# A change to a kernel

A Trainium2 kernel in raw Bass for eight cores. Each change is traced through the code before it is run; then its result is given, and at the end why.

## The inputs

From the reference program:

~~~python
kernel_name = 'mk_seq_postln_d1_jaxref_r8_d8bcbc'
_drawn_inputs = setup_inputs
def setup_inputs(seed: int=0):
    np.random.seed(seed)
    _w = jnp.asarray
    def _L0_attn_setup():
        import jax, jax.numpy as jnp
        import numpy as np
        NUM_HEADS = 16
        key = jax.random.key(seed)
        ks = jax.random.split(key, 5)
        B, S, D = (2, 256, 128)
        q = jax.random.normal(ks[0], (B, S, D), dtype=jnp.float32)
        k = jax.random.normal(ks[1], (B, S, D), dtype=jnp.float32)
        v = jax.random.normal(ks[2], (B, S, D), dtype=jnp.float32)
        in_w = jax.random.normal(ks[3], (3 * D, D), dtype=jnp.float32) * 0.02
        qkv_bias = jnp.zeros((3 * D,), dtype=jnp.float32)
        out_w = jax.random.normal(ks[4], (D, D), dtype=jnp.float32) * 0.02
        out_b = jnp.zeros((D,), dtype=jnp.float32)
        return {'q': q, 'k': k, 'v': v, 'in_w': in_w, 'qkv_bias': qkv_bias, 'out_w': out_w, 'out_b': out_b}
    _L0_attn_in = _L0_attn_setup()
    def _L0_ffn_setup():
        import jax, jax.numpy as jnp
        import numpy as np
        DIM = 128
        HIDDEN = 384
        SCALE = 1.0 / 127.0
        def _dequant(w_int, dtype):
            return w_int.astype(dtype) * jnp.asarray(SCALE, dtype)
        key = jax.random.key(seed)
        k_x, k_g, k_u, k_d = jax.random.split(key, 4)
        x = jax.random.normal(k_x, (4, 256, DIM), dtype=jnp.float32)
        w_gate = jax.random.randint(k_g, (HIDDEN, DIM), -127, 128, dtype=jnp.int32)
        w_up = jax.random.randint(k_u, (HIDDEN, DIM), -127, 128, dtype=jnp.int32)
        w_down = jax.random.randint(k_d, (DIM, HIDDEN), -127, 128, dtype=jnp.int32)
        return {'x': x, 'w_gate': w_gate, 'w_up': w_up, 'w_down': w_down}
    _L0_ffn_in = _L0_ffn_setup()
    _d = {'L0_attn_q': _L0_attn_in['q'], 'L0_attn_k': _L0_attn_in['k'], 'L0_attn_v': _L0_attn_in['v'], 'L0_attn_in_w': _L0_attn_in['in_w'], 'L0_attn_qkv_bias': _L0_attn_in['qkv_bias'], 'L0_attn_out_w': _L0_attn_in['out_w'], 'L0_attn_out_b': _L0_attn_in['out_b'], 'L0_ffn_w_gate': _L0_ffn_in['w_gate'], 'L0_ffn_w_up': _L0_ffn_in['w_up'], 'L0_ffn_w_down': _L0_ffn_in['w_down']}
    _x0 = _d['L0_attn_q']
    _d['L0_attn_q'] = jax.random.normal(jax.random.fold_in(jax.random.key(seed), 1), (8, 512, 128), dtype=_x0.dtype)
    del _x0
    return _d
def setup_inputs(seed=0):
    import zlib
    import numpy as np
    out = dict(_drawn_inputs(seed))
    spreads = {'L0_attn_qkv_bias': (0.0, 0.1), 'L0_attn_out_b': (0.0, 0.1)}
    factors = {'L0_attn_in_w': 8.0}
    for name, (base, spread) in spreads.items():
        noise = np.random.default_rng([zlib.crc32(name.encode()), seed]).standard_normal(out[name].shape)
        drawn = base * np.exp(spread * noise) if base else spread * noise
        out[name] = jnp.asarray(drawn.astype(out[name].dtype))
    for name, factor in factors.items():
        out[name] = (out[name] * factor).astype(out[name].dtype)
    return out
~~~

## The kernel

This version passes the check below. Parts that the changes do not touch are left out, as marked.

~~~python
from contextlib import ExitStack
import numpy as np
import concourse.bass as bass
from concourse import mybir
from concourse.bass_utils import run_bass_kernel_spmd
ALU = mybir.AluOpType
ACT = mybir.ActivationFunctionType
AX = mybir.AxisListType
F32 = mybir.dt.float32
BF16 = mybir.dt.bfloat16
I32 = mybir.dt.int32
NCORES = 8
P = 128
S = 512
D = 128
H = 16
HD = D // H
HID = 384
C = HID // P
J = 4
G = H // J
HALVES = 2
HALF = S // HALVES
NT = HALF // P
KT = S // P
UNITS = HALVES * G
TILES = NT * J
PAIRS = H // 2
SLOTS = 8
SHIFT_SLOTS = 2
WIDE_FROM = (UNITS - 2) * TILES
Q_PART, K_PART = (0, 0, 0, 1, 1, 2), (0, 1, 2, 0, 1, 0)
Q_SLOT, K_SLOT = (2, 5, 7), (2, 3, 4)
PARTS = 3
HEAD_ROWS = HD * SLOTS
SHIFT_ROWS = 2 * TILES
OROWS = 32
BANKS = 3
LEAD, GROWTH = 12, 5
DIRECT = (0,)
SPREAD_AT, FILL, WARM_STEPS = 9, 3, (1, 4)
SHIFT_AT, KEEP_SHIFT_AT, LAST_SHIFT_AT = 3, 1, 1
KEEP_AT, TURN_AT, FINISH_AT = 3, 6, 7
EPS = 1e-5
WEIGHT_SCALE = 1.0 / 127.0
SCORE_SCALE = 1.0 / float(HD) ** 0.5
TWO_ONES = float(np.uint32(0x3F803F80).view(np.float32))
WQ, WK, BIAS_Q, BIAS_K, ONES, FIRST = 0, P, 2 * P, 2 * P + 1, 2 * P + 2, 2 * P + 3
WV, WO, V_BIAS, IDENT, O_BIAS, LATER = 0, P, 2 * P, 3 * P, 4 * P, 4 * P + 1
def build_program():
    nc = bass.Bass("TRN2", target_bir_lowering=False)
    first_in = nc.dram_tensor("first_in", [P, FIRST], F32, kind="ExternalInput").ap()
    xT_in = nc.dram_tensor("xT_in", [P, S], F32, kind="ExternalInput").ap()
    later_in = nc.dram_tensor("later_in", [P, LATER], F32, kind="ExternalInput").ap()
    pick_in = nc.dram_tensor("pick_in", [P, 2, 2, PARTS, P], BF16, kind="ExternalInput").ap()
    ffn_in = nc.dram_tensor("ffn_in", [P, 3, HID], I32, kind="ExternalInput").ap()
    out = nc.dram_tensor("out", [S, D], F32, kind="ExternalOutput").ap()
    out_rows = out.rearrange("(h t p) d -> h p t d", h=HALVES, p=P)
    with ExitStack() as ctx:
        def sb(name, shape, dt=F32):
            return ctx.enter_context(nc.sbuf_tensor(name, shape, dt))
        def sem(name):
            return ctx.enter_context(nc.semaphore(name))
# ... lines 64 to 67 left out
        w_int = sb("w_int", [P, 3, HID], I32)
        w_ffn = sb("w_ffn", [P, 3, HID])
        eps = sb("eps", [P, NT])
        minus_half = sb("minus_half", [P, NT])
        q_rest, k_rest = sb("q_rest", [P, S]), sb("k_rest", [P, S])
        q_parts, k_parts = sb("q_parts", [P, SLOTS, S], BF16), sb("k_parts", [P, SLOTS, S], BF16)
# ... lines 74 to 76 left out
        primer = sb("primer", [P, 5])
        v_rows = sb("v_rows", [P, KT, P])
        v_ones = sb("v_ones", [P, G, KT, J, OROWS])
        neg_max = sb("neg_max", [P, 2, 2, TILES // 2])
        ident_bf = sb("ident_bf", [P, P], BF16)
# ... lines 82 to 85 left out
        o_raw = sb("o_raw", [P, 2, HALF])
        recip = sb("recip", [P, 2, NT, J])
        o_rows = sb("o_rows", [P, HALVES, NT, P])
        oT = sb("oT", [P, HALVES, HALF])
        xT_biased = sb("xT_biased", [P, S])
        x1, result = (sb(name, [P, HALVES, NT, P]) for name in ("x1", "result"))
        norm1, norm2 = ([sb(f"{name}{k}", [P, HALVES, NT, *width]) for name, width in
                         (("stats", (6,)), ("mean_var", (2,)), ("var_eps", ()), ("rstd", ()))] for k in (1, 2))
        x1T = sb("x1T", [P, HALVES, HALF])
        silu = sb("silu", [P, HALVES, C, HALF])
        hidden = sb("hidden", [P, HALVES, C, HALF])
        ps_a = ctx.enter_context(nc.psum_tensor("ps_a", [P, BANKS, S], F32))
        ps_b = ctx.enter_context(nc.psum_tensor("ps_b", [P, BANKS, S], F32))
        ps_o = ctx.enter_context(nc.psum_tensor("ps_o", [P, S], F32))
        ps_m = ctx.enter_context(nc.psum_tensor("ps_m", [P, S], F32))
# ... lines 101 to 115 left out
        k_filled = [sem(f"k_filled{p}") for p in range(PAIRS)]
        shift_filled = [sem(f"shift_filled{u}") for u in range(UNITS)]
        v_kept, v_filled = sem("v_kept"), sem("v_filled")
        w_scaled, x_bias_added = sem("w_scaled"), sem("x_bias_added")
        a_scored, a_reduced = sem("a_scored"), sem("a_reduced")
        max_split, shift_turned, shift_kept = sem("max_split"), sem("shift_turned"), sem("shift_kept")
        ident_made, spread_set = sem("ident_made"), sem("spread_set")
        b_scored, exp_done, pv_done = sem("b_scored"), sem("exp_done"), sem("pv_done")
        o_kept, o_turned, recip_made, o_rows_made = sem("o_kept"), sem("o_turned"), sem("recip_made"), sem("o_rows_made")
        rows_turned, rows_kept, out_made = sem("rows_turned"), sem("rows_kept"), sem("out_made")
        stats1, stats2, mv1, mv2 = sem("stats1"), sem("stats2"), sem("mv1"), sem("mv2")
        var1, var2, rstd1, rstd2 = sem("var1"), sem("var2"), sem("rstd1"), sem("rstd2")
        std1, std2 = sem("std1"), sem("std2")
        x1_made, x1T_made, x1T_kept = sem("x1_made"), sem("x1T_made"), sem("x1T_kept")
        gate_made, up_made, silu_done = sem("gate_made"), sem("up_made"), sem("silu_done")
        hidden_done, down_made = sem("hidden_done"), sem("down_made")
        result_made, stored = sem("result_made"), sem("stored")
        ident = later[:, IDENT:IDENT + P]
        y1 = ps_a[:, 0, 0:P], ps_a[:, 1, 0:P]
        y2 = (ps_a[:, 2, 0:P], ps_a[:, 2, P:2 * P]), y1
        gate_banks = ps_b[:, 0, :], ps_b[:, 1, :], ps_b[:, 2, :]
        up_banks = tuple(bank[:, HALF:2 * HALF] for bank in gate_banks), (ps_o[:, 0:HALF], ps_m[:, 0:HALF], ps_b[:, 0, HALF:2 * HALF])
        def b_bank(m):
            if m < WIDE_FROM or (m - WIDE_FROM) % (BANKS + 1) < BANKS:
                return ps_b[:, m % BANKS if m < WIDE_FROM else (m - WIDE_FROM) % (BANKS + 1), :]
            return ps_a[:, BANKS - 1, :]
        def b_bank_free(m):
            if m < WIDE_FROM + BANKS:
                return exp_done, m - BANKS + 1
            return (a_reduced, UNITS * TILES) if m == WIDE_FROM + BANKS else (exp_done, m - BANKS)
        def place(u):
            return divmod(u, G)
        def head(g, j):
            return (J * g + j) // 2, j % 2
        def scored_by(m):
            return min(UNITS * TILES, LEAD + m + min(m, GROWTH))
        block = ctx.enter_context(nc.Block())
        @block.sync
        def _(sp):
# ... lines 155 to 158 left out
            def fill_q(half, p):
                sp.dma_start(q_stack[:, half, p // 2, p % 2, :],
                             q_parts[2 * HD * p:2 * HD * (p + 1), :, HALF * half:HALF * (half + 1)]
                             ).then_inc(q_filled[half][p], 16)
            def fill_k(p):
                sp.dma_start(k_stack[:, p, :], k_parts[2 * HD * p:2 * HD * (p + 1), :, :]).then_inc(k_filled[p], 16)
            def fill_shift(u):
                half, g = place(u)
                sp.wait_ge(shift_kept, u)
                sp.dma_start(q_stack[0:P:HEAD_ROWS // 2, half, g, :, :].rearrange("c j s -> c (j s)"),
                             shift_parts[:, u % 2, :]).then_inc(shift_filled[u], 16)
# ... lines 170 to 193 left out
        def _(pe):
            pe.wait_ge(warm_set, 1)
            def keep_warm_in(bank, count):
                for _ in range(count):
                    pe.matmul(bank, warm[:, 0:P], warm[:, :], start=True, stop=True)
# ... lines 199 to 244 left out
            def score_b(m):
                u, b = divmod(m, TILES)
                (half, g), (kp, j) = place(u), divmod(b, J)
                p, hh = head(g, j)
                rows = slice(HEAD_ROWS * hh, HEAD_ROWS * (hh + 1))
                if b == 0:
                    pe.wait_ge(shift_filled[u], 2 if u in DIRECT else 16)
                if m >= BANKS:
                    pe.wait_ge(*b_bank_free(m))
                else:
                    pe.wait_ge(*((k_rested, 1), (k_rested, 2), (q_rested, 1))[m])
                for i in range(2):
# ... lines 257 to 259 left out
                last.then_inc(b_scored, 1)
            def weigh_values(u, kt):
                half, g = place(u)
                kp, i = divmod(kt, 2)
                if i == 0:
                    pe.wait_ge(exp_done, TILES * u + J * (kp + 1))
                if kt == 0:
                    pe.wait_ge(v_filled, g + 1)
                    if u == 0:
                        pe.wait_ge(q_rested, 2)
                    else:
                        pe.wait_ge(o_kept, u)
                for j in range(J):
                    last = pe.matmul(ps_o[OROWS * j:OROWS * (j + 1), 0:HALF], v_ones[:, g, kt, j, :],
                                     probs[:, u % 2, kp, j, HALF * i:HALF * (i + 1)], start=(kt == 0), stop=(kt == KT - 1))
                if i == 1:
                    last.then_inc(pv_done, 1)
            def turn_shift(u, free):
                pe.wait_ge(max_split, 2 * u + 2)
                pe.wait_ge(*free)
                if u in DIRECT:
                    for n in range(TILES // 2):
                        last = pe.matmul(ps_m[:, P * n:P * (n + 1)], max_spread[:, n, :], ident_bf[:, :],
                                         start=True, stop=True)
                else:
                    last = pe.matmul(ps_m[0:SHIFT_ROWS, 0:P], max_parts[:, u % 2, :, :, :]
                                     .rearrange("p h c n -> p (h c n)"), ident_bf[:, :], start=True, stop=True)
                last.then_inc(shift_turned, 1)
            def turn_outputs(u, free):
                pe.wait_ge(o_kept, u + 1)
                pe.wait_ge(*free)
                for t in range(NT):
                    last = pe.transpose(ps_m[:, t * P:(t + 1) * P], o_raw[:, u % 2, t * P:(t + 1) * P], ident)
                last.then_inc(o_turned, 1)
            def turn_rows(half, free):
                pe.wait_ge(o_rows_made, G * (half + 1))
                pe.wait_ge(*free)
                for t in range(NT):
                    last = pe.transpose(ps_m[:, t * P:(t + 1) * P], o_rows[:, half, t, :], ident)
                last.then_inc(rows_turned, 1)
            def residual_in(half, free):
                pe.wait_ge(x_bias_added, 1)
                pe.wait_ge(*free)
                for t in range(NT):
                    at = HALF * half + P * t
                    pe.matmul(y1[t], xT_biased[:, at:at + P], ident, start=True, stop=False)
            def project_out(half):
                pe.wait_ge(rows_kept, half + 1)
                for t in range(NT):
                    last = pe.matmul(y1[t], oT[:, half, t * P:(t + 1) * P], later[:, WO:WO + P], start=False, stop=True)
                last.then_inc(out_made, 1)
            def turn_x1(half, free):
                pe.wait_ge(x1_made, half + 1)
                pe.wait_ge(*free)
                for t in range(NT):
                    last = pe.transpose(ps_m[:, t * P:(t + 1) * P], x1[:, half, t, :], ident)
                last.then_inc(x1T_made, 1)
            def gate(half, c, free):
                pe.wait_ge(x1T_kept, half + 1)
                pe.wait_ge(w_scaled, 3)
                pe.wait_ge(*free)
                pe.matmul(gate_banks[c][:, 0:HALF], w_ffn[:, 0, c * P:(c + 1) * P], x1T[:, half, :],
                          start=True, stop=True).then_inc(gate_made, 1)
            def up(half, c, *free):
                for bank_free in free:
                    pe.wait_ge(*bank_free)
                pe.matmul(up_banks[half][c], w_ffn[:, 1, c * P:(c + 1) * P], x1T[:, half, :],
                          start=True, stop=True).then_inc(up_made, 1)
            def x1_in(half, t):
                pe.matmul(y2[half][t], ident, x1[:, half, t, :], start=True, stop=False)
            def down(half, c, t):
                pe.wait_ge(hidden_done, C * half + c + 1)
                last = pe.matmul(y2[half][t], hidden[:, half, c, t * P:(t + 1) * P],
                                 w_ffn[:, 2, c * P:(c + 1) * P], start=False, stop=(c == C - 1))
                if (c, t) == (C - 1, NT - 1):
                    last.then_inc(down_made, 1)
            for n in range(LEAD):
# ... lines 337 to 339 left out
                if n < LEAD - 1:
                    keep_warm_in(ps_b[:, BANKS - 1, :], 1 if n else 2)
                if n == SPREAD_AT:
                    pe.wait_ge(ident_made, 1)
                    turn_shift(0, (v_kept, 1))
            keep_warm_in(ps_b[:, BANKS - 1, :], FILL)
            pe.wait_ge(q_rested, 2)
            for m in range(UNITS * TILES):
                u, s = divmod(m, TILES)
                for n in range(scored_by(m), scored_by(m + 1)):
                    if WARM_STEPS[0] <= m < WARM_STEPS[1]:
                        keep_warm_in(ps_o[:, :], 1)
                    score_a(n)
                score_b(m)
                if s == 0 and u >= 1:
                    for kt in (0, 1):
                        weigh_values(u - 1, kt)
                if (u, s) == (G + 2, 1):
                    residual_in(0, (a_reduced, UNITS * TILES))
                if (u, s) == (G + 2, 2):
                    project_out(0)
                if (u, s) == (UNITS - 1, 1):
                    turn_x1(0, (o_rows_made, UNITS - 2))
                if s == (SHIFT_AT if u < G + 2 else LAST_SHIFT_AT) and u + 1 < UNITS:
                    turn_shift(u + 1, (shift_filled[0], 2) if u == 0 else (shift_kept, 1) if u == 1 else (o_rows_made, u - 1))
                if s == 3 and u >= 1:
                    for kt in (2, 3):
                        weigh_values(u - 1, kt)
                if (u, s) == (G + 1, 3):
                    turn_rows(0, (shift_kept, u + 1))
                if s == TURN_AT and 1 <= u < UNITS - 1:
                    turn_outputs(u - 1, (rows_kept, 1) if u == G + 1 else (shift_kept, u + 1))
            residual_in(1, (x1_made, 1))
            turn_outputs(UNITS - 2, (x1T_kept, 1))
            for kt in (0, 1):
                weigh_values(UNITS - 1, kt)
            gate(0, 0, (exp_done, UNITS * TILES - BANKS))
            for kt in (2, 3):
                weigh_values(UNITS - 1, kt)
            up(0, 0)
            gate(0, 1, (exp_done, UNITS * TILES - BANKS + 1))
            up(0, 1)
            turn_outputs(UNITS - 1, (o_rows_made, UNITS - 1))
            gate(0, 2, (exp_done, UNITS * TILES - BANKS + 2))
            up(0, 2)
            turn_rows(1, (o_rows_made, UNITS))
            pe.wait_ge(exp_done, UNITS * TILES)
            x1_in(0, 0)
            for c in range(C - 1):
                down(0, c, 0)
            project_out(1)
            down(0, C - 1, 0)
            x1_in(0, 1)
            for c in range(C):
                down(0, c, 1)
            turn_x1(1, (rows_kept, 2))
            for t in range(NT):
                x1_in(1, t)
            gate(1, 0, (hidden_done, 1))
            gate(1, 1, (hidden_done, 2))
            up(1, 0, (o_kept, UNITS))
            gate(1, 2, (hidden_done, C))
            up(1, 1, (x1T_kept, 2))
            for t in range(NT):
                down(1, 0, t)
            up(1, 2, (silu_done, C + 1))
            for c in range(1, C):
                for t in range(NT):
                    down(1, c, t)
        @block.scalar
        def _(act):
            act.dma_start(xT[:, :], xT_in).then_inc(xT_loaded, 16)
            act.wait_ge(warm_set, 1)
            act.activation(primer[:, 4:5], warm[:, 0:1], ACT.Exp)
            def first_part(made, n, dst, bank, bias, done):
                act.wait_ge(made, n + 1)
                act.activation(dst, bank[:, 0:HALF], ACT.Identity, bias=bias).then_inc(done, 1)
            def second_part(rested, n, dst, src, done):
                act.wait_ge(rested, n + 1)
                act.copy(dst, src).then_inc(done, 1)
            cols = [slice(HALF * n, HALF * (n + 1)) for n in range(2)]
            bias_q, bias_k = first[:, BIAS_Q:BIAS_Q + 1], first[:, BIAS_K:BIAS_K + 1]
            for n in range(2):
                first_part(k_made, n, k_parts[:, K_SLOT[0], cols[n]], ps_b[:, n, :], bias_k, k_first)
            first_part(q_made, 0, q_parts[:, Q_SLOT[0], cols[0]], ps_b[:, 2, :], bias_q, q_first)
            for n in range(2):
                second_part(k_rested, n, k_parts[:, K_SLOT[1], cols[n]], k_rest[:, cols[n]], k_second)
            second_part(q_rested, 0, q_parts[:, Q_SLOT[1], cols[0]], q_rest[:, cols[0]], q_second)
            first_part(q_made, 1, q_parts[:, Q_SLOT[0], cols[1]], ps_o, bias_q, q_first)
            act.wait_ge(k_picked, 1)
            act.activation(k_stack[:, 0, :], ps_a[:, 0, :], ACT.Identity, bias=first[:, ONES:ONES + 1]
                           ).then_inc(k_stacked[0], 1)
            act.wait_ge(q_picked, 1)
            act.copy(q_stack[:, 0, 0, :, :].rearrange("p j s -> p (j s)"), ps_a[:, 1, :]).then_inc(q_stacked, 1)
            act.wait_ge(v_made, 1)
            act.copy(v_rows[:, :, :].rearrange("p t n -> p (t n)"), ps_m[:, :]).then_inc(v_kept, 1)
            second_part(q_rested, 1, q_parts[:, Q_SLOT[1], cols[1]], q_rest[:, cols[1]], q_second)
            act.copy(q_parts[:, 3:5, cols[1]], q_parts[:, 2:3, cols[1]].to_broadcast([P, 2, HALF])
                     ).then_inc(q_late_repeated, 1)
            act.wait_ge(q_second, 2)
            act.copy(q_parts[:, 6, cols[1]], q_parts[:, 5, cols[1]]).then_inc(q_late_repeated, 1)
            act.wait_ge(ffn_loaded, 16)
            for w, scale in enumerate((WEIGHT_SCALE, WEIGHT_SCALE, WEIGHT_SCALE)):
                act.mul(w_ffn[:, w, :], w_int[:, w, :], scale).then_inc(w_scaled, 1)
            def exponential(m):
                u, b = divmod(m, TILES)
                kp, j = divmod(b, J)
                act.wait_ge(b_scored, m + 1)
                if u >= 2:
                    act.wait_ge(pv_done, 2 * (u - 2) + kp + 1)
                act.activation(probs[:, u % 2, kp, j, :], b_bank(m), ACT.Exp, scale=SCORE_SCALE
                               ).then_inc(exp_done, 1)
            def keep_shift_rows(u, hh):
                half, g = place(u)
                row = HEAD_ROWS * hh
                act.wait_ge(shift_turned, u + 1)
                act.copy(q_stack[row:row + SHIFT_SLOTS, half, g, :, :].rearrange("c j s -> c (j s)"),
                         ps_m[row:row + SHIFT_SLOTS, :]).then_inc(shift_filled[u], 1)
            def keep_shift(u):
                act.wait_ge(shift_turned, u + 1)
                if u >= 3:
                    act.wait_ge(shift_filled[u - 2], 16)
                act.copy(shift_parts[:, u % 2, :], ps_m[0:SHIFT_ROWS, 0:P]).then_inc(shift_kept, 1)
            def keep_outputs(u):
                act.wait_ge(pv_done, 2 * u + 2)
                if u >= 2:
                    act.wait_ge(o_turned, u - 1)
                act.copy(o_raw[:, u % 2, :], ps_o[:, 0:HALF]).then_inc(o_kept, 1)
            def keep_rows(half):
                act.wait_ge(rows_turned, half + 1)
                act.copy(oT[:, half, :], ps_m[:, 0:HALF]).then_inc(rows_kept, 1)
            def keep_x1T(half):
                act.wait_ge(x1T_made, half + 1)
                act.copy(x1T[:, half, :], ps_m[:, 0:HALF]).then_inc(x1T_kept, 1)
            def gate_silu(half, c):
                act.wait_ge(*((gate_made, C * half + c + 1) if half else (up_made, c + 1)))
                act.activation(silu[:, half, c, :], gate_banks[c][:, 0:HALF], ACT.Silu).then_inc(silu_done, 1)
            keep_shift_rows(0, 0)
            for m in range(UNITS * TILES):
                u, s = divmod(m, TILES)
                exponential(m)
                if s == KEEP_SHIFT_AT and u + 1 < UNITS:
                    keep_shift(u + 1)
                if s == KEEP_AT and u >= 1:
                    keep_outputs(u - 1)
                if (u, s) == (G + 1, 3):
                    keep_rows(0)
                if (u, s) == (UNITS - 1, 2):
                    keep_x1T(0)
            def deviation(norm, mv_done, done):
                _, mean_var, std, _ = norm
                act.wait_ge(mv_done, 2)
                act.activation(std[:, 1, :], mean_var[:, 1, :, 1], ACT.Sqrt, bias=eps[:, 0:1]).then_inc(done, 1)
            act.wait_ge(const_set, 2)
            act.activation(primer[:, 0:1], eps[:, 0:1], ACT.Silu)
            for c in range(C):
                gate_silu(0, c)
            act.activation(primer[:, 1:2], eps[:, 0:1], ACT.Sqrt)
            deviation(norm1, mv1, std1)
            act.activation(primer[:, 2:3], eps[:, 0:1], ACT.Silu)
            for c in range(C):
                gate_silu(1, c)
            act.activation(primer[:, 3:4], eps[:, 0:1], ACT.Sqrt)
            deviation(norm2, mv2, std2)
        @block.vector
        def _(dve):
            dve.memset(warm[:, :].bitcast(F32), 0.0).then_inc(warm_set, 1)
            for parts, word in ((q_parts, 0.0), (k_parts, TWO_ONES)):
                dve.memset(parts[:, 0:SHIFT_SLOTS, :].rearrange("p c s -> p (c s)").bitcast(F32), word
                           ).then_inc(slots_set, 1)
            cols = [slice(HALF * n, HALF * (n + 1)) for n in range(2)]
            bias_q, bias_k = first[:, BIAS_Q:BIAS_Q + 1], first[:, BIAS_K:BIAS_K + 1]
            def rest(part_made, n, rest_of, bank, bias, parts, done):
                dve.wait_ge(part_made, n + 1)
                dve.scalar_tensor_tensor(out=rest_of[:, cols[n]], in0=bank[:, 0:HALF], scalar=bias,
                                         in1=parts[:, 2, cols[n]], op0=ALU.add, op1=ALU.subtract).then_inc(done, 1)
            def third_part(rested, second_made, n, rest_of, second, third, done):
                dve.wait_ge(rested, n + 1)
                dve.wait_ge(second_made, n + 1)
                dve.tensor_tensor(third[:, cols[n]], rest_of[:, cols[n]], second[:, cols[n]], ALU.subtract
                                  ).then_inc(done, 1)
            def repeat(parts, to, part, columns, done):
                dve.tensor_copy(parts[:, to, columns], parts[:, part:part + 1, columns]
                                .to_broadcast(parts[:, to, columns].shape)).then_inc(done, 1)
            for n in range(2):
                rest(k_first, n, k_rest, ps_b[:, n, :], bias_k, k_parts, k_rested)
            rest(q_first, 0, q_rest, ps_b[:, 2, :], bias_q, q_parts, q_rested)
            for n in range(2):
                third_part(k_rested, k_second, n, k_rest, k_parts[:, K_SLOT[1], :], k_parts[:, K_SLOT[2], :], k_split)
            third_part(q_rested, q_second, 0, q_rest, q_parts[:, Q_SLOT[1], :], q_parts[:, Q_SLOT[2], :], q_split)
            repeat(k_parts, slice(5, 8, 2), 2, slice(0, S), k_repeated)
            repeat(k_parts, slice(6, 7), 3, slice(0, S), k_repeated)
            dve.wait_ge(k_picked, 1)
            dve.tensor_scalar(k_stack[:, 1, :], ps_a[:, 2, :], first[:, ONES:ONES + 1], None, ALU.add
                              ).then_inc(k_stacked[1], 1)
            repeat(q_parts, slice(3, 5), 2, cols[0], q_repeated)
            repeat(q_parts, slice(6, 7), 5, cols[0], q_repeated)
            def maxima(n):
                u, a = divmod(n, TILES)
                t, j = divmod(a, J)
                dve.wait_ge(a_scored, n + 1)
                at = NT * (j // 2) + t
                dve.tensor_reduce(neg_max[:, u % 2, j % 2, at:at + 1], ps_a[:, n % BANKS, :], AX.X, ALU.max,
                                  negate=True).then_inc(a_reduced, 1)
            def keep_shift_rows(u, hh):
                half, g = place(u)
                row = HEAD_ROWS * hh
                dve.wait_ge(shift_turned, u + 1)
                dve.tensor_copy(q_stack[row:row + SHIFT_SLOTS, half, g, :, :].rearrange("c j s -> c (j s)"),
                                ps_m[row:row + SHIFT_SLOTS, :]).then_inc(shift_filled[u], 1)
            def sums_inverse(u):
                dve.wait_ge(o_turned, u + 1)
                turned = ps_m[:, 0:HALF].rearrange("p (t j r) -> p t j r", t=NT, j=J)
                dve.reciprocal(recip[:, u % 2, :, :], turned[:, :, :, HD]).then_inc(recip_made, 1)
            def finish_heads(u):
                half, g = place(u)
                turned = ps_m[:, 0:HALF].rearrange("p (t j r) -> p t j r", t=NT, j=J)
                dve.wait_ge(recip_made, u + 1)
                dve.tensor_tensor(o_rows[:, half, :, J * HD * g:J * HD * (g + 1)]
                                  .rearrange("p t (j d) -> p t j d", j=J), turned[:, :, :, 0:HD],
                                  recip[:, u % 2, :, :].rearrange("p t (j o) -> p t j o", o=1)
                                  .to_broadcast([P, NT, J, HD]), ALU.mult).then_inc(o_rows_made, 1)
            def statistics(half, made, y, norm, stats_done, mv_done):
                stats, mean_var = norm[:2]
                dve.wait_ge(made, half + 1)
                for t in range(NT):
                    dve.bn_stats(stats[:, half, t, :], y[t]).then_inc(stats_done, 1)
                for t in range(NT):
                    dve.wait_ge(stats_done, NT * half + t + 1)
                    last = dve.bn_aggr(mean_var[:, half, t, :], stats[:, half, t, :])
                last.then_inc(mv_done, 1)
            def inverse(norm, var_ready, done):
                _, _, std, rstd = norm
                dve.wait_ge(var_ready, 1)
                dve.reciprocal(rstd[:, 1, :], std[:, 1, :]).then_inc(done, 1)
            def normalize(half, dst, y, norm, rstd_ready, done):
                _, mean_var, _, rstd = norm
                dve.wait_ge(rstd_ready, half + 1)
                for t in range(NT):
                    last = dve.tensor_scalar(dst[:, half, t, :], y[t], mean_var[:, half, t, 0:1],
                                             rstd[:, half, t:t + 1], ALU.subtract, ALU.mult)
                last.then_inc(done, 1)
            def keep_outputs(u):
                dve.wait_ge(pv_done, 2 * u + 2)
                dve.wait_ge(o_turned, u - 1)
                dve.tensor_copy(o_raw[:, u % 2, :], ps_o[:, 0:HALF]).then_inc(o_kept, 1)
            def keep_rows(half):
                dve.wait_ge(rows_turned, half + 1)
                dve.tensor_copy(oT[:, half, :], ps_m[:, 0:HALF]).then_inc(rows_kept, 1)
            def keep_x1T(half):
                dve.wait_ge(x1T_made, half + 1)
                dve.tensor_copy(x1T[:, half, :], ps_m[:, 0:HALF]).then_inc(x1T_kept, 1)
            def hidden_product(half, c):
                n = C * half + c
                dve.wait_ge(silu_done, n + 1)
                dve.wait_ge(up_made, n + 1)
                dve.tensor_tensor(hidden[:, half, c, :], silu[:, half, c, :], up_banks[half][c], ALU.mult
                                  ).then_inc(hidden_done, 1)
            def statistics_1(half):
                statistics(half, out_made, y1, norm1, stats1, mv1)
            def statistics_2(half):
                statistics(half, down_made, y2[half], norm2, stats2, mv2)
            for n in range(LEAD):
                maxima(n)
                if n == 0:
                    rest(q_first, 1, q_rest, ps_o, bias_q, q_parts, q_rested)
                if n == SPREAD_AT + 0:
                    keep_shift_rows(0, 1)
            for m in range(UNITS * TILES):
                u, s = divmod(m, TILES)
                for n in range(scored_by(m), scored_by(m + 1)):
                    maxima(n)
                if s == FINISH_AT and u >= 1:
                    sums_inverse(u - 1)
                    finish_heads(u - 1)
                if (u, s) == (G + 2, 0):
                    statistics_1(0)
                if (u, s) == (G + 2, 3):
                    normalize(0, x1, y1, norm1, rstd1, x1_made)
            keep_outputs(UNITS - 1)
            hidden_product(0, 0)
            sums_inverse(UNITS - 1)
            finish_heads(UNITS - 1)
            hidden_product(0, 1)
            keep_rows(1)
            hidden_product(0, 2)
            statistics_1(1)
            inverse(norm1, std1, rstd1)
            normalize(1, x1, y1, norm1, rstd1, x1_made)
            keep_x1T(1)
            statistics_2(0)
            for c in range(C):
                hidden_product(1, c)
            normalize(0, result, y2[0], norm2, rstd2, result_made)
            statistics_2(1)
            inverse(norm2, std2, rstd2)
            normalize(1, result, y2[1], norm2, rstd2, result_made)
        @block.gpsimd
        def _(pool):
            pool.memset(v_ones[:, :, :, :, :], 1.0).then_inc(ones_set, 1)
            pool.memset(minus_half[:, :], -0.5).then_inc(const_set, 1)
            pool.memset(eps[:, :], EPS).then_inc(const_set, 1)
# ... lines 642 to 650 left out
            for g in range(G):
                cols = slice(J * HD * g, J * HD * (g + 1))
                bias = later[:, V_BIAS:V_BIAS + P][:, cols].rearrange("p (o j d) -> p o j d", o=1, j=J)
                pool.tensor_tensor(v_ones[:, g, :, :, 0:HD], v_rows[:, :, cols].rearrange("p t (j d) -> p t j d", j=J),
                                   bias.to_broadcast([P, KT, J, HD]), ALU.add).then_inc(v_filled, 1)
            pool.wait_ge(xT_loaded, 16)
            pool.tensor_scalar(xT_biased[:, :], xT[:, :], later[:, O_BIAS:O_BIAS + 1], 1.0, ALU.add, ALU.mult
                               ).then_inc(x_bias_added, 1)
            def split_maxima(u):
                if u in DIRECT:
                    spread = max_spread[:, :, :].rearrange("p n (h r) -> p h n r", h=2)
                    high, low = spread[:, :, :, 0], spread[:, :, :, 1]
                else:
                    high, low = max_parts[:, u % 2, :, 0, :], max_parts[:, u % 2, :, 1, :]
                pool.wait_ge(a_reduced, TILES * (u + 1))
                if u >= 2:
                    pool.wait_ge(shift_turned, u - 1)
                pool.tensor_copy(high, neg_max[:, u % 2, :, :]).then_inc(max_split, 1)
                pool.wait_ge(max_split, 2 * u + 1)
                pool.tensor_tensor(low, neg_max[:, u % 2, :, :], high, ALU.subtract).then_inc(max_split, 1)
            def inverse_deviation(half, norm, mv_done, var_ready, ready):
                _, mean_var, var_eps, rstd = norm
                pool.wait_ge(mv_done, half + 1)
                pool.tensor_tensor(var_eps[:, half, :], mean_var[:, half, :, 1], eps[:, :], ALU.add
                                   ).then_inc(var_ready, 1)
                pool.wait_ge(var_ready, half + 1)
                pool.tensor_tensor(rstd[:, half, :], var_eps[:, half, :], minus_half[:, :], ALU.pow
                                   ).then_inc(ready, 1)
# ... lines 679 to 702 left out
        np.eye(P, dtype=np.float32), np.asarray(L0_attn_out_b)[:, None]], axis=1)
# ... lines 704 to 711 left out
~~~

## The check

Each version is built for the chip and then run in the instruction-level simulator with its race detector on. The run must end, and the outputs must be finite and agree with the reference within bounds. A version can fail by a data race, a semaphore race, a deadlock, NaN or inf, wrong values, a read of memory that it has not written, or a refusal by the build. The simulator fills memory that was never written with NaN and refuses most reads of bytes that still belong to an earlier tile.

## Change 1, to the kernel above

~~~diff
--- before.py
+++ after.py
@@ -39,7 +39,8 @@
 LEAD, GROWTH = 12, 5
 DIRECT = (0,)
 SPREAD_AT, FILL, WARM_STEPS = 9, 3, (1, 4)
-SHIFT_AT, KEEP_SHIFT_AT, LAST_SHIFT_AT = 3, 1, 1
+WARM_TAIL = 3, 2
+SHIFT_AT, KEEP_SHIFT_AT, LAST_SHIFT_AT = 2, 1, 1
 KEEP_AT, TURN_AT, FINISH_AT = 3, 6, 7
 EPS = 1e-5
 WEIGHT_SCALE = 1.0 / 127.0
@@ -126,15 +127,17 @@
         stats1, stats2, mv1, mv2 = sem("stats1"), sem("stats2"), sem("mv1"), sem("mv2")
         var1, var2, rstd1, rstd2 = sem("var1"), sem("var2"), sem("rstd1"), sem("rstd2")
         std1, std2 = sem("std1"), sem("std2")
+        last_kept = [sem(f"last_kept{t}") for t in range(NT)]
         x1_made, x1T_made, x1T_kept = sem("x1_made"), sem("x1T_made"), sem("x1T_kept")
         gate_made, up_made, silu_done = sem("gate_made"), sem("up_made"), sem("silu_done")
         hidden_done, down_made = sem("hidden_done"), sem("down_made")
         result_made, stored = sem("result_made"), sem("stored")
         ident = later[:, IDENT:IDENT + P]
         y1 = ps_a[:, 0, 0:P], ps_a[:, 1, 0:P]
-        y2 = (ps_a[:, 2, 0:P], ps_a[:, 2, P:2 * P]), y1
+        y2 = (ps_a[:, 2, 0:P], ps_o[:, 0:P]), y1
         gate_banks = ps_b[:, 0, :], ps_b[:, 1, :], ps_b[:, 2, :]
-        up_banks = tuple(bank[:, HALF:2 * HALF] for bank in gate_banks), (ps_o[:, 0:HALF], ps_m[:, 0:HALF], ps_b[:, 0, HALF:2 * HALF])
+        up_banks = (tuple(bank[:, HALF:2 * HALF] for bank in gate_banks),
+                    (ps_m[:, 0:HALF], ps_b[:, 0, HALF:2 * HALF], ps_b[:, 1, HALF:2 * HALF]))
         def b_bank(m):
             if m < WIDE_FROM or (m - WIDE_FROM) % (BANKS + 1) < BANKS:
                 return ps_b[:, m % BANKS if m < WIDE_FROM else (m - WIDE_FROM) % (BANKS + 1), :]
@@ -286,9 +289,12 @@
                                      .rearrange("p h c n -> p (h c n)"), ident_bf[:, :], start=True, stop=True)
                 last.then_inc(shift_turned, 1)
             def turn_outputs(u, free):
-                pe.wait_ge(o_kept, u + 1)
+                if u < UNITS - 1:
+                    pe.wait_ge(o_kept, u + 1)
                 pe.wait_ge(*free)
                 for t in range(NT):
+                    if u == UNITS - 1:
+                        pe.wait_ge(last_kept[t], 1)
                     last = pe.transpose(ps_m[:, t * P:(t + 1) * P], o_raw[:, u % 2, t * P:(t + 1) * P], ident)
                 last.then_inc(o_turned, 1)
             def turn_rows(half, free):
@@ -304,8 +310,8 @@
                     at = HALF * half + P * t
                     pe.matmul(y1[t], xT_biased[:, at:at + P], ident, start=True, stop=False)
             def project_out(half):
-                pe.wait_ge(rows_kept, half + 1)
-                for t in range(NT):
+                for t in range(NT):
+                    pe.wait_ge(rows_kept, NT * half + t + 1)
                     last = pe.matmul(y1[t], oT[:, half, t * P:(t + 1) * P], later[:, WO:WO + P], start=False, stop=True)
                 last.then_inc(out_made, 1)
             def turn_x1(half, free):
@@ -368,42 +374,40 @@
                 if (u, s) == (G + 1, 3):
                     turn_rows(0, (shift_kept, u + 1))
                 if s == TURN_AT and 1 <= u < UNITS - 1:
-                    turn_outputs(u - 1, (rows_kept, 1) if u == G + 1 else (shift_kept, u + 1))
+                    turn_outputs(u - 1, (rows_kept, NT) if u == G + 1 else (shift_kept, u + 1))
             residual_in(1, (x1_made, 1))
             turn_outputs(UNITS - 2, (x1T_kept, 1))
-            for kt in (0, 1):
+            for kt in range(KT):
                 weigh_values(UNITS - 1, kt)
             gate(0, 0, (exp_done, UNITS * TILES - BANKS))
-            for kt in (2, 3):
-                weigh_values(UNITS - 1, kt)
+            turn_outputs(UNITS - 1, (o_rows_made, UNITS - 1))
             up(0, 0)
             gate(0, 1, (exp_done, UNITS * TILES - BANKS + 1))
+            turn_rows(1, (o_rows_made, UNITS))
             up(0, 1)
-            turn_outputs(UNITS - 1, (o_rows_made, UNITS - 1))
             gate(0, 2, (exp_done, UNITS * TILES - BANKS + 2))
+            project_out(1)
             up(0, 2)
-            turn_rows(1, (o_rows_made, UNITS))
             pe.wait_ge(exp_done, UNITS * TILES)
-            x1_in(0, 0)
+            for t in range(NT):
+                x1_in(0, t)
             for c in range(C - 1):
-                down(0, c, 0)
-            project_out(1)
-            down(0, C - 1, 0)
-            x1_in(0, 1)
-            for c in range(C):
-                down(0, c, 1)
-            turn_x1(1, (rows_kept, 2))
+                for t in range(NT):
+                    down(0, c, t)
+            keep_warm_in(ps_m[:, :], WARM_TAIL[0])
+            turn_x1(1, (rows_kept, 2 * NT))
             for t in range(NT):
                 x1_in(1, t)
+            keep_warm_in(ps_b[:, 0, :], WARM_TAIL[1])
             gate(1, 0, (hidden_done, 1))
             gate(1, 1, (hidden_done, 2))
-            up(1, 0, (o_kept, UNITS))
-            gate(1, 2, (hidden_done, C))
-            up(1, 1, (x1T_kept, 2))
+            up(1, 0)
+            gate(1, 2, (silu_done, C))
+            up(1, 1, (silu_done, C + 1))
             for t in range(NT):
-                down(1, 0, t)
-            up(1, 2, (silu_done, C + 1))
-            for c in range(1, C):
+                down(0, C - 1, t)
+            up(1, 2, (silu_done, C + 2))
+            for c in range(C):
                 for t in range(NT):
                     down(1, c, t)
         @block.scalar
@@ -467,7 +471,7 @@
                 act.copy(o_raw[:, u % 2, :], ps_o[:, 0:HALF]).then_inc(o_kept, 1)
             def keep_rows(half):
                 act.wait_ge(rows_turned, half + 1)
-                act.copy(oT[:, half, :], ps_m[:, 0:HALF]).then_inc(rows_kept, 1)
+                act.copy(oT[:, half, :], ps_m[:, 0:HALF]).then_inc(rows_kept, NT)
             def keep_x1T(half):
                 act.wait_ge(x1T_made, half + 1)
                 act.copy(x1T[:, half, :], ps_m[:, 0:HALF]).then_inc(x1T_kept, 1)
@@ -492,11 +496,12 @@
                 act.activation(std[:, 1, :], mean_var[:, 1, :, 1], ACT.Sqrt, bias=eps[:, 0:1]).then_inc(done, 1)
             act.wait_ge(const_set, 2)
             act.activation(primer[:, 0:1], eps[:, 0:1], ACT.Silu)
-            for c in range(C):
-                gate_silu(0, c)
+            gate_silu(0, 0)
+            gate_silu(0, 1)
             act.activation(primer[:, 1:2], eps[:, 0:1], ACT.Sqrt)
             deviation(norm1, mv1, std1)
             act.activation(primer[:, 2:3], eps[:, 0:1], ACT.Silu)
+            gate_silu(0, 2)
             for c in range(C):
                 gate_silu(1, c)
             act.activation(primer[:, 3:4], eps[:, 0:1], ACT.Sqrt)
@@ -579,13 +584,15 @@
                     last = dve.tensor_scalar(dst[:, half, t, :], y[t], mean_var[:, half, t, 0:1],
                                              rstd[:, half, t:t + 1], ALU.subtract, ALU.mult)
                 last.then_inc(done, 1)
-            def keep_outputs(u):
-                dve.wait_ge(pv_done, 2 * u + 2)
-                dve.wait_ge(o_turned, u - 1)
-                dve.tensor_copy(o_raw[:, u % 2, :], ps_o[:, 0:HALF]).then_inc(o_kept, 1)
-            def keep_rows(half):
+            def keep_last(t):
+                dve.wait_ge(pv_done, 2 * UNITS)
+                dve.wait_ge(o_turned, UNITS - 2)
+                cols = slice(t * P, (t + 1) * P)
+                dve.tensor_copy(o_raw[:, (UNITS - 1) % 2, cols], ps_o[:, cols]).then_inc(last_kept[t], 1)
+            def keep_rows(half, t):
                 dve.wait_ge(rows_turned, half + 1)
-                dve.tensor_copy(oT[:, half, :], ps_m[:, 0:HALF]).then_inc(rows_kept, 1)
+                cols = slice(t * P, (t + 1) * P)
+                dve.tensor_copy(oT[:, half, cols], ps_m[:, cols]).then_inc(rows_kept, 1)
             def keep_x1T(half):
                 dve.wait_ge(x1T_made, half + 1)
                 dve.tensor_copy(x1T[:, half, :], ps_m[:, 0:HALF]).then_inc(x1T_kept, 1)
@@ -616,20 +623,23 @@
                     statistics_1(0)
                 if (u, s) == (G + 2, 3):
                     normalize(0, x1, y1, norm1, rstd1, x1_made)
-            keep_outputs(UNITS - 1)
-            hidden_product(0, 0)
+            for t in range(NT):
+                keep_last(t)
             sums_inverse(UNITS - 1)
             finish_heads(UNITS - 1)
+            hidden_product(0, 0)
+            for t in range(NT):
+                keep_rows(1, t)
             hidden_product(0, 1)
-            keep_rows(1)
-            hidden_product(0, 2)
             statistics_1(1)
             inverse(norm1, std1, rstd1)
             normalize(1, x1, y1, norm1, rstd1, x1_made)
             keep_x1T(1)
+            hidden_product(0, 2)
+            hidden_product(1, 0)
+            hidden_product(1, 1)
             statistics_2(0)
-            for c in range(C):
-                hidden_product(1, c)
+            hidden_product(1, 2)
             normalize(0, result, y2[0], norm2, rstd2, result_made)
             statistics_2(1)
             inverse(norm2, std2, rstd2)
~~~

### Trace

1. Hunks in order.
 - Constants: `SHIFT_AT` 3→2, new `WARM_TAIL = 3, 2`.
 - Semaphores and banks: new `last_kept[0..1]`. `y2[0][1]` moves from `ps_a` bank 2 to `ps_o[:, 0:P]`. `up_banks[1]` becomes `ps_m`, `ps_b` bank 0 upper, `ps_b` bank 1 upper.
 - `turn_outputs` waits on `last_kept[t]` for unit 7. `project_out` waits on `rows_kept` per t.
 - PE tail: reordered, waits of `gate(1, 2)` and the `up(1, c)` changed, warm matmuls added into `ps_m` and `ps_b` bank 0.
 - ACT: `keep_rows` increments by `NT`; `gate_silu(0, 2)` moves behind `deviation`.
 - DVE: `keep_last(t)` and `keep_rows(half, t)` replace whole copies; `hidden_product` calls move.

2. Sizes: G=4, NT=2, J=4, TILES=8, UNITS=8, C=3, BANKS=3, WIDE_FROM=48, 64 steps. Does `SHIFT_AT = 2` make PE wait for maxima not yet scored? `turn_shift(1)` at m=2 needs `max_split` 4, hence `a_reduced` 16. By then `scored_by(3)` = 12+3+3 = 18. A middle trip, u=3, m=26: needs 40, `scored_by(27)` = 44. At u=5, m=42: needs 56, has 60. At u=6 the turn is at s=1, unchanged. DVE reaches maximum 8u+15 at step 8u-2, ahead of `sums_inverse(u-2)` at 8u-1. No cycle.

3. Is `ps_m` free one step sooner? For u=3 the wait is `(o_rows_made, 2)`, met by `finish_heads(1)`, the last reader after `turn_outputs(1)` at u=2, s=6. No `ps_m` user sits between s=2 and s=3, and `turn_rows(0)` at (5,3) still waits for `shift_kept` 6. ACT waits for `shift_turned` after `exponential(8u+1)`; PE's `score_b(8u+2)` needs only `exp_done` 8u. This works.

4. Counts of `rows_kept`: ACT adds 2 for half 0, DVE adds 1 and 1. `project_out(0)` waits 1 then 2, `project_out(1)` waits 3 then 4, `turn_outputs(4)` waits `NT`=2, `turn_x1(1)` waits 4. Only ACT's single increment meets 1 and 2. DVE's come after `rows_turned` 2, which PE reaches after it has waited on ACT's value. The Trainium skill's overview gives compute semaphores an increment of 1; whether the builder refuses `then_inc(rows_kept, NT)` with 2 is not settled by it, so a small doubt stays.

5. Unit 7 outputs. `keep_last(t)` waits `pv_done` 16 and `o_turned` 6, so `o_raw[:, 1]` is no longer read by unit 5's transpose. It writes columns 0:128, then 128:256, and each increments its own `last_kept[t]`. PE waits on that before transposing the same columns. `o_kept` now ends at 7; the printed waits need at most 7, since `up(1, 0, (o_kept, UNITS))` is gone. `turn_outputs(7)` also waits `o_rows_made` 7, given by DVE at m=63 before `keep_last`. No cycle.

6. PE against DVE through the middle of the tail. PE issues `up(0,0)` (`up_made` 1), `gate(0,1)`, `turn_rows(1)` on `o_rows_made` 8. DVE gives 8 in `finish_heads(7)`, then `hidden_product(0,0)` needs `up_made` 1 and `silu_done` 1: both available. `keep_rows(1, 0)` and `(1, 1)` follow `rows_turned` 2, and `project_out(1)` proceeds. Then `up(0,2)` makes `up_made` 3.

7. `x1_in(0, 1)` starts `ps_o[:, 0:P]`. Were DVE's reads of `ps_o` finished? PE waited on both `last_kept` inside `turn_outputs(7)`, ahead of `x1_in(0, 1)`: yes. The two y2 groups of half 0 now lie in different banks, so the start in `x1_in(0, 1)` cannot clear the written bits of the t=0 group, to which the interleaved `down(0, c, t)` still add. `ps_a` bank 2 is free by `pe.wait_ge(exp_done, UNITS * TILES)`.

8. Warm matmuls. Three cover all of `ps_m`: the last readers, `keep_rows(1, t)`, ended at `rows_kept` 4, which `project_out(1)` waited on. Two cover `ps_b` bank 0: ACT's silu(0,0) and DVE's product(0,0) ended before `hidden_done` 1, which `down(0, 0, 0)` waited on. Neither is a hazard.

9. Second half, deadlock question. DVE order: product(0,1), statistics_1(1), normalize, `keep_x1T(1)`, products (0,2), (1,0), (1,1), statistics_2(0), product(1,2). ACT: silu(0,0), silu(0,1), deviation on `mv1` 2, silu(0,2) giving 3, silu(1,0) on `gate_made` 4, and so on. `deviation` needs `project_out(1)` only. Product(1,1) needs `up_made` 5, issued before `down(0, 2, t)`; statistics_2(0) needs `down_made` 1 after that; product(1,2) needs `up_made` 6, which waits `silu_done` 5. All resolve.

10. Bank by bank for half 1. `gate(1, 0, (hidden_done, 1))` writes bank 0 and `gate(1, 1, (hidden_done, 2))` bank 1, each after both readers. `up(1, 0)` writes `ps_m`, free because `gate(1, 0)` waited `x1T_kept` 2. `up(1, 1, (silu_done, C + 1))` writes bank 0 upper after silu(1,0) has read it. `up(1, 2, (silu_done, C + 2))` writes bank 1 upper after silu(1,1). These respect whole banks.

11. `gate(1, 2, (silu_done, C))` replaces `(hidden_done, C)`. It writes `ps_b[:, 2, 0:256]`. What else uses bank 2? `up_banks[0][2]` is `ps_b[:, 2, 256:512]`, read by DVE in `hidden_product(0, 2)`. That product waits `silu_done` 3 and `up_made` 3; the gate also waits `silu_done` 3. So one increment releases both. Does another wait order them? DVE now issues product(0,2) after `keep_x1T(1)`, so `x1T_kept` 2 does not cover it. PE's `hidden_done` waits before this gate reach only 2. The first PE wait for 3 is `down(0, C - 1, t)`, after the gate. The product has no wait for PE having not yet written. Nothing orders them.

12. Does it matter with disjoint columns? The Trainium skill's PSUM page says an engine pair on the same bank and quadrant at once collides even on disjoint columns, and that guards must be by bank and quadrant. Both accesses span all 128 partitions of bank 2. PE has three fp32 matmuls before this gate, so DVE often finishes first; when silu(0,2) is late, behind the table switch, both start together. The old wait excluded this.

13. Remaining: `y1[t]` restarts in `x1_in(1, t)` after `x1_made` 2, so normalize has read it. statistics_2(0) reads `ps_a` bank 2 and `ps_o` while PE writes `ps_b` bank 1 and `ps_a` banks 0 and 1, which are separate. `gate_silu(1, 2)` reads bank 2 lower after `gate_made` 6, after product(0,2) on DVE only if timing helps; the same missing order makes ACT and DVE possible co-readers.

14. Weighing: values are right in all traced orders and no cycle appears. The unordered pair in `ps_b` bank 2, the gate(1,2) write against the product(0,2) read, is the one fault found. It shares no bytes, so a detector working by byte alone would let it through; one that counts bank conflicts reports it. The forecast is a race on that bank, with a lesser doubt about the increment of 2.

Verdict before the run: it fails with a data race (chance of passing: 36 in 100).

### Result

The version failed with a data race.

~~~text
PsumBankConflict: PSUM bank conflict (core 0): PE WRITE(ps_b) and the earlier DVE READ(ps_b) both use PSUM bank 5, partitions 0-31, and nothing orders them: the earlier instruction is DVE instruction #117 and engine PE is only synchronized with DVE instructions through #116.
Prior Instruction I-1337 : DVE TensorTensor out=[dt.float32@hidden_set+512:[[1536, 128], [1, 256]]] in=[dt.float32@silu_set+512:[[1536, 128], [1, 256]], dt.float32@ps_b_set+1280:[[1536, 128], [1, 256]]] op=AluOpType.mult  update:S[hidden_done]++1
Current Instruction I-809 :  PE Matmult out=[dt.float32@ps_b_set+1024:[[1536, 128], [1, 256]]] in=[dt.float32@x1T_set+256:[[512, 128], [1, 256]], dt.float32@w_ffn_set+256:[[1152, 128], [1, 128]]] start_tensor_calc=True stop_tensor_calc=True tile_size=(128, 128) tile_position=(0, 0)  update:S[gate_made]++1
~~~

## Trying a fix

Step 11 found this fault: PE's write is `gate(1, 2, (silu_done, C))`, and DVE instruction #117 is `hidden_product(0, 2)`, reading `ps_b` bank 2, reported as PSUM bank 5. `x1T_kept` orders PE only through #116. The gate must wait for `hidden_done` 3.

~~~diff
--- before.py
+++ after.py
@@ -403,5 +403,5 @@
             gate(1, 1, (hidden_done, 2))
             up(1, 0)
-            gate(1, 2, (silu_done, C))
+            gate(1, 2, (hidden_done, C))
             up(1, 1, (silu_done, C + 1))
             for t in range(NT):
~~~

`hidden_done` 3 comes after the product's read, which itself waited for `silu_done` 3, so both readers of bank 2 precede the gate and `gate_silu(1, 2)`. The new risk is a cycle, but `hidden_product(0, 2)` needs only `x1T_kept` 2, `silu_done` 3 and `up_made` 3, all reached without this gate. `down(0, C - 1, t)` already needed that count. Other tail banks trace as ordered; a fault resting on left-out lines remains a small doubt. Chance of passing: 92 in 100.

The patched version passed the check.

The pass confirms that `hidden_done` 3 orders the pair, with no deadlock; the patched version was not run on a chip. It cures the fault with one wait and gives up the overlap of `gate(1, 2)` with `hidden_product(0, 2)`. "The gate must wait for `hidden_done` 3" is too strong: placing that product between `statistics_1(1)` and `keep_x1T(1)` would let `x1T_kept` 2 cover it, untested here. Its old place ahead of `statistics_1(1)` would deadlock, since `gate_silu(0, 2)` now follows `deviation`, which waits for that call's `mv1` count.

## Why change 1 failed

The deciding rule comes from the message and the Trainium skill's PSUM page: two engines may not use one bank and quadrant at once, disjoint columns included. Before the change, `gate(1, 2, (hidden_done, C))` protected these lines, and so did the wait for `x1T_kept` 2 in `gate(1, 0)`, since `hidden_product(0, 2)` stood ahead of `keep_x1T(1)`. The change weakened the first wait and moved the product out of reach of the second. That page measured the error, wrong reads and status 1004 on trn2, so on a chip the run would be at risk of that error and of wrong data when the two overlap; this kernel was not run there.

The trace in hindsight. Step 11 decided it: "So one increment releases both", with the remark that `x1T_kept` 2 does not cover the moved product. Steps 7 to 10 hold as well: the patched version keeps those lines and passed.

The result shows that bank conflicts are reported without shared bytes. Step 4's doubt about an increment of 2 is settled for the check, since the patched version keeps it and passed. Step 13's second pair, ACT's `gate_silu(1, 2)` beside DVE's `hidden_product(0, 2)`, was not reported on its own. The patched version orders it too: that silu waits for `gate_made` 6, which now comes after `hidden_done` 3. The verdict did not use left-out lines.

To carry over. When a PSUM wait is weakened, or an access is moved in its queue, list every access by another engine to the same bank and quadrant, reads and writes, other columns included, and find the wait that orders each.
